# GRU over 256 time steps with output projection and residual add

A Trainium2 kernel in raw Bass, and a series of changes to it. Each change is traced through the code, then its result is given.

Each pass of the loop covers four time steps, two chunks of two steps, and the chunks alternate over halves of r_ps and c_ps and over the pairs z_ps and y_ps. The scalar engine seeds PSUM columns with biases, the tensor engine accumulates input products for the next chunk and recurrent products for the current step onto those seeds, and sigmoid and tanh read the sums. The vector engine forms r*h, z*h, (1-z)*c and the new state, and adds the residual rows to y_ps. The tensor engine starts part of the next reset gate early, from zh_sb and u_sb, because the new state is their sum. The sync engine reloads xt_sb and moves residual and output rows, and counting semaphores order all engines.

## The reference

~~~python
import numpy as np
import jax
import jax.numpy as jnp
def _softmax(x, axis=-1):
    return jax.nn.softmax(x, axis=axis)
def _gelu(x):
    return jax.nn.gelu(x, approximate=True)
def _silu(x):
    return jax.nn.silu(x)
def _sigmoid(x):
    return jax.nn.sigmoid(x)
def _layernorm(x, axis=-1, eps=1e-05):
    m = jnp.mean(x, axis=axis, keepdims=True)
    v = jnp.var(x, axis=axis, keepdims=True)
    return (x - m) / jnp.sqrt(v + eps)
def _scatter_add(tgt, idx, src, axis=0):
    return tgt.at[idx].add(src)
def _segment_sum(src, seg, n):
    return jax.ops.segment_sum(src, seg, n)
kernel_name = 'mk_cond_resid_d1_seqx_r4_8652c8'
def setup_inputs(seed: int=0):
    np.random.seed(seed)
    _w = jnp.asarray
    def _rec_inputs():
        import jax
        import jax.numpy as jnp
        _rk = jax.random.key(seed)
        x = 0.0001044 + 1 * jax.random.normal(jax.random.fold_in(_rk, 1), (32, 256, 256), jnp.float32)
        _lenS = 256 - jax.random.randint(jax.random.fold_in(_rk, 7), (32,), 0, max(1, 256 // 4) + 1, jnp.int32)
        _lenS2 = 256 - jax.random.randint(jax.random.fold_in(_rk, 8), (32,), 0, max(1, 256 // 4) + 1, jnp.int32)
        cond_1024 = 0.00141218 + 0.997886 * jax.random.normal(jax.random.fold_in(_rk, 11), (32, 256), jnp.float32)
        return (x, cond_1024)
    x, cond_1024 = _rec_inputs()
    def _L0_cond_setup():
        import jax, jax.numpy as jnp
        import numpy as np
        B, T, C = (64, 128, 256)
        key = jax.random.key(seed)
        ks = jax.random.split(key, 17)
        s_in = 1.0 / np.sqrt(C)
        def lin(kw, kb, fan_in):
            s = 1.0 / np.sqrt(fan_in)
            W = jax.random.uniform(kw, (C, fan_in), jnp.float32, -s, s)
            b = jax.random.uniform(kb, (C,), jnp.float32, -s, s)
            return (W, b)
        Wxz, bxz = lin(ks[0], ks[1], C)
        Whz, bhz = lin(ks[2], ks[3], C)
        Wxr, bxr = lin(ks[4], ks[5], C)
        Whr, bhr = lin(ks[6], ks[7], C)
        Wxh, bxh = lin(ks[8], ks[9], C)
        Whh, bhh = lin(ks[10], ks[11], C)
        Whq, bhq = lin(ks[12], ks[13], C)
        X = jax.random.normal(ks[14], (B, T, C), jnp.float32)
        h0 = jax.random.normal(ks[15], (B, C), jnp.float32)
        return {'X': X, 'h0': h0, 'Wxz': Wxz, 'bxz': bxz, 'Whz': Whz, 'bhz': bhz, 'Wxr': Wxr, 'bxr': bxr, 'Whr': Whr, 'bhr': bhr, 'Wxh': Wxh, 'bxh': bxh, 'Whh': Whh, 'bhh': bhh, 'Whq': Whq, 'bhq': bhq}
    _L0_cond_all = _L0_cond_setup()
    _L0_cond_in = {k: v for k, v in _L0_cond_all.items() if k in ('Wxz', 'bxz', 'Whz', 'bhz', 'Wxr', 'bxr', 'Whr', 'bhr', 'Wxh', 'bxh', 'Whh', 'bhh', 'Whq', 'bhq')}
    del _L0_cond_all
    return {'x': x, 'cond_1024': cond_1024, 'L0_cond_Wxz': _L0_cond_in['Wxz'], 'L0_cond_bxz': _L0_cond_in['bxz'], 'L0_cond_Whz': _L0_cond_in['Whz'], 'L0_cond_bhz': _L0_cond_in['bhz'], 'L0_cond_Wxr': _L0_cond_in['Wxr'], 'L0_cond_bxr': _L0_cond_in['bxr'], 'L0_cond_Whr': _L0_cond_in['Whr'], 'L0_cond_bhr': _L0_cond_in['bhr'], 'L0_cond_Wxh': _L0_cond_in['Wxh'], 'L0_cond_bxh': _L0_cond_in['bxh'], 'L0_cond_Whh': _L0_cond_in['Whh'], 'L0_cond_bhh': _L0_cond_in['bhh'], 'L0_cond_Whq': _L0_cond_in['Whq'], 'L0_cond_bhq': _L0_cond_in['bhq']}
def reference(x, cond_1024, L0_cond_Wxz, L0_cond_bxz, L0_cond_Whz, L0_cond_bhz, L0_cond_Wxr, L0_cond_bxr, L0_cond_Whr, L0_cond_bhr, L0_cond_Wxh, L0_cond_bxh, L0_cond_Whh, L0_cond_bhh, L0_cond_Whq, L0_cond_bhq):
    import jax
    import jax.numpy as jnp
    def _L0_cond_ref(X, h0, Wxz, bxz, Whz, bhz, Wxr, bxr, Whr, bhr, Wxh, bxh, Whh, bhh, Whq, bhq):
        import jax, jax.numpy as jnp
        import numpy as np
        B, T, C = (64, 128, 256)
        Xz = jnp.einsum('btc,hc->tbh', X, Wxz) + bxz
        Xr = jnp.einsum('btc,hc->tbh', X, Wxr) + bxr
        Xh = jnp.einsum('btc,hc->tbh', X, Wxh) + bxh
        def step(H, xs):
            xz, xr, xh = xs
            Z = jax.nn.sigmoid(xz + H @ Whz.T + bhz)
            R = jax.nn.sigmoid(xr + H @ Whr.T + bhr)
            H_tilda = jnp.tanh(xh + R * H @ Whh.T + bhh)
            H_new = Z * H + (1.0 - Z) * H_tilda
            Y = H_new @ Whq.T + bhq
            return (H_new, Y)
        _, Ys = jax.lax.scan(step, h0, (Xz, Xr, Xh))
        return jnp.transpose(Ys, (1, 0, 2))
    x = x + _L0_cond_ref(x, cond_1024, L0_cond_Wxz, L0_cond_bxz, L0_cond_Whz, L0_cond_bhz, L0_cond_Wxr, L0_cond_bxr, L0_cond_Whr, L0_cond_bhr, L0_cond_Wxh, L0_cond_bxh, L0_cond_Whh, L0_cond_bhh, L0_cond_Whq, L0_cond_bhq)
    return x
_drawn_inputs = setup_inputs
def setup_inputs(seed=0):
    import zlib
    import numpy as np
    out = dict(_drawn_inputs(seed))
    spreads = {}
    factors = {'L0_cond_bxz': 21.65,
     'L0_cond_Whz': 3.845,
     'L0_cond_bhz': 23.279,
     'L0_cond_Wxr': 8.0,
     'L0_cond_bxr': 64.0,
     'L0_cond_Whr': 40.972,
     'L0_cond_bhr': 64.0,
     'L0_cond_bxh': 3.155,
     'L0_cond_bhh': 3.53}
    for name, (base, spread) in spreads.items():
        noise = np.random.default_rng([zlib.crc32(name.encode()), seed]).standard_normal(out[name].shape)
        drawn = base * np.exp(spread * noise) if base else spread * noise
        out[name] = jnp.asarray(drawn.astype(out[name].dtype))
    for name, factor in factors.items():
        out[name] = (out[name] * factor).astype(out[name].dtype)
    return out
~~~

## The kernel

This version passes the check below.

~~~python
import concourse.bass as bass
from concourse import mybir
from contextlib import ExitStack
B = 32
T = 256
C = 256
P = 128
K = C // P
NQ = P // B
CS = 2
NC = T // CS
W = CS * B
SLOTS = 2 * CS
NIT = NC // 2
PAD = 2
DMA = 16
R, N, Z = range(3)
ROUNDS = 24
WCOLS = 192
AHEAD = [((1, 0),)] + [((0, 0), (1, 0), (1, 1))] * (SLOTS - 1)
def gru_kernel(nc, xt, xr, h0t, wx, whz, whr, whh, whq, bxh, bq, out):
    fp32 = mybir.dt.float32
    bf16 = mybir.dt.bfloat16
    ALU = mybir.AluOpType
    ACT = mybir.ActivationFunctionType
    ctx = ExitStack()
    with ctx:
        def sb(name, shape, dt=fp32):
            return ctx.enter_context(nc.sbuf_tensor(name, shape, dt))
        def banks(name, n):
            return ctx.enter_context(nc.psum_tensor(name, [P, n, 512], fp32))
        def sem(name):
            return ctx.enter_context(nc.semaphore(name))
        wx_sb = sb("wx_sb", [P, 3, K, C])
        whz_sb = sb("whz_sb", [P, K, C])
        whr_sb = sb("whr_sb", [P, K, C])
        whh_sb = sb("whh_sb", [P, K, C])
        whq_sb = sb("whq_sb", [P, K, C])
        bxh_sb = sb("bxh_sb", [P, 2, K, 3])
        b_sb = sb("b_sb", [P, K, 3])
        bq_sb = sb("bq_sb", [P, P])
        ones_sb = sb("ones_sb", [P, WCOLS], bf16)
        act_warm = sb("act_warm", [1, 1])
        res_seen = sb("res_seen", [1, 1])
        xt_sb = sb("xt_sb", [P, 2, K, W])
        xres_sb = sb("xres_sb", [P, 2, P])
        o_sb = sb("o_sb", [P, 2, P])
        h_sb = sb("h_sb", [P, K, SLOTS, B])
        r_sb = sb("r_sb", [P, K, B])
        rh_sb = sb("rh_sb", [P, K, B])
        z_sb = sb("z_sb", [P, K, B])
        zh_sb = sb("zh_sb", [P, K, B])
        c_sb = sb("c_sb", [P, K, B])
        u_sb = sb("u_sb", [P, K, B])
        r_ps = banks("r_ps", K)
        c_ps = banks("c_ps", K)
        z_ps = [banks(f"z_ps{p}", 1) for p in range(2)]
        y_ps = [banks(f"y_ps{p}", 1) for p in range(2)]
        s_wx = [sem(f"s_wx{gate}") for gate in (R, N, Z)]
        s_whz = sem("s_whz")
        s_whr = sem("s_whr")
        s_whh = sem("s_whh")
        s_whq = sem("s_whq")
        s_b = sem("s_b")
        s_bq = sem("s_bq")
        s_init = sem("s_init")
        s_xt = [sem(f"s_xt{p}") for p in range(2)]
        s_rows = [sem(f"s_rows{p}") for p in range(2)]
        s_ones = sem("s_ones")
        s_warm = sem("s_warm")
        s_bias = sem("s_bias")
        s_seed0 = sem("s_seed0")
        s_seed_r = sem("s_seed_r")
        s_seed_c = sem("s_seed_c")
        s_seed_z = sem("s_seed_z")
        s_seed_y = sem("s_seed_y")
        s_xt_used = sem("s_xt_used")
        s_r_ps = [sem(f"s_r_ps{o}") for o in range(K)]
        s_z_ps = sem("s_z_ps")
        s_c_ps = [sem(f"s_c_ps{o}") for o in range(K)]
        s_y_ps = sem("s_y_ps")
        s_r = [sem(f"s_r{o}") for o in range(K)]
        s_z = sem("s_z")
        s_c = [sem(f"s_c{o}") for o in range(K)]
        s_rh = [sem(f"s_rh{k}") for k in range(K)]
        s_u = [sem(f"s_u{k}") for k in range(K)]
        s_h = [sem(f"s_h{k}") for k in range(K)]
        s_zh = sem("s_zh")
        s_res = sem("s_res")
        block = ctx.enter_context(nc.Block())
        @block.sync
        def _(sp):
            sp.dma_start(xt_sb[:, 0], xt[PAD]).then_inc(s_xt[0], DMA)
            for gate in (R, N, Z):
                sp.dma_start(wx_sb[:, gate], wx[gate]).then_inc(s_wx[gate], DMA)
            sp.dma_start(xt_sb[:, 1], xt[PAD + 1]).then_inc(s_xt[1], DMA)
            sp.dma_start(bq_sb[:], bq).then_inc(s_bq, DMA)
            sp.dma_start(whq_sb[:], whq).then_inc(s_whq, DMA)
            for p in range(2):
                sp.dma_start(xres_sb[:, p], xr[p]).then_inc(s_rows[p], DMA)
            with sp.Fori(0, NIT) as i:
                for p in range(2):
                    c = i * 2 + p
                    sp.wait_ge(s_xt_used, c + 1)
                    sp.dma_start(xt_sb[:, p], xt[c + 2 + PAD]).then_inc(s_xt[p], DMA)
                    sp.wait_ge(s_res, c * CS + 2 * CS)
                    sp.dma_start(out[c], o_sb[:, p]).then_inc(s_rows[p], DMA)
                    sp.dma_start(xres_sb[:, p], xr[c + PAD]).then_inc(s_rows[p], DMA)
            for p in range(2):
                sp.wait_ge(s_res, (NC + p + 2) * CS)
                sp.dma_start(out[NC + p], o_sb[:, p]).then_inc(s_rows[p], DMA)
            for p in range(2):
                sp.wait_ge(s_xt[p], DMA * (NIT + 1))
                sp.wait_ge(s_rows[p], DMA * 2 * (NIT + 1))
        @block.scalar
        def _(act):
            act.dma_start(bxh_sb[:], bxh).then_inc(s_b, DMA)
            act.dma_start(h_sb[:, :, SLOTS - 1], h0t).then_inc(s_init, DMA)
            act.dma_start(whr_sb[:], whr).then_inc(s_whr, DMA)
            act.dma_start(whz_sb[:], whz).then_inc(s_whz, DMA)
            act.dma_start(whh_sb[:], whh).then_inc(s_whh, DMA)
            act.wait_ge(s_ones, 1)
            nc.scalar.activation(act_warm[:], ones_sb[0:1, 0:1], ACT.Sigmoid)
            def seed(ps, gate):
                return nc.scalar.copy(ps, b_sb[:, :, gate:gate + 1].to_broadcast([P, K, W]))
            def z_view(p):
                return z_ps[p][:, 0, 0:K * W].rearrange("p (o c) -> p o c", o=K)
            def seed_y(p):
                return nc.scalar.copy(y_ps[p][:, 0, 0:P], bq_sb[:])
            act.wait_ge(s_bias, 1)
            act.wait_ge(s_warm, 1)
            seed(r_ps[:, :, 0:W], R).then_inc(s_seed0, 1)
            seed(c_ps[:, :, 0:W], N).then_inc(s_seed0, 1)
            seed(c_ps[:, :, W:2 * W], N).then_inc(s_seed_c, CS)
            seed(z_view(0), Z).then_inc(s_seed0, 1)
            seed(z_view(1), Z).then_inc(s_seed_z, CS)
            act.wait_ge(s_warm, 2)
            act.wait_ge(s_bq, DMA)
            act.wait_ge(s_whq, DMA)
            seed_y(1).then_inc(s_seed_y, CS)
            with act.Fori(0, NIT) as i:
                for u in range(SLOTS):
                    t = i * SLOTS + u
                    p, s = divmod(u, CS)
                    here = slice(B * u, B * u + B)
                    for o in range(K):
                        act.wait_ge(s_r_ps[o], t + 1)
                        nc.scalar.activation(r_sb[:, o], r_ps[:, o, here], ACT.Sigmoid).then_inc(s_r[o], 1)
                    if s == 0:
                        seed(r_ps[:, :, W * (1 - p):W * (1 - p) + W], R).then_inc(s_seed_r, CS)
                    act.wait_ge(s_z_ps, t + 1)
                    nc.scalar.activation(z_sb[:], z_view(p)[:, :, B * s:B * s + B], ACT.Sigmoid).then_inc(s_z, 1)
                    if s == CS - 1:
                        act.wait_ge(s_res, t + CS)
                        seed_y(p).then_inc(s_seed_y, CS)
                    for o in range(K):
                        act.wait_ge(s_c_ps[o], t + 1)
                        nc.scalar.activation(c_sb[:, o], c_ps[:, o, here], ACT.Tanh).then_inc(s_c[o], 1)
                    if s == CS - 1:
                        act.wait_ge(s_xt[p], (i + 2) * DMA)
                        for o in range(K):
                            act.wait_ge(s_c[o], t + 1)
                        seed(c_ps[:, :, W * p:W * p + W], N).then_inc(s_seed_c, CS)
                        seed(z_view(p), Z).then_inc(s_seed_z, CS)
        @block.vector
        def _(dve):
            nc.vector.memset(ones_sb[:], 1.0).then_inc(s_ones, 1)
            dve.wait_ge(s_b, DMA)
            nc.vector.tensor_tensor(b_sb[:], bxh_sb[:, 0], bxh_sb[:, 1], ALU.add).then_inc(s_bias, 1)
            dve.wait_ge(s_init, DMA)
            for k in range(K):
                nc.vector.memset(u_sb[:, k], 0.0).then_inc(s_u[k], 1)
                nc.vector.memset(h_sb[:, k, CS], 0.0).then_inc(s_h[k], 1)
            nc.vector.memset(res_seen[:], 0.0).then_inc(s_res, CS)
            def residual(p, chunk, row_dmas):
                dve.wait_ge(s_rows[p], row_dmas)
                dve.wait_ge(s_y_ps, chunk + PAD + 1)
                nc.vector.tensor_tensor(o_sb[:, p], y_ps[p][:, 0, 0:P], xres_sb[:, p], ALU.add).then_inc(s_res, CS)
            with dve.Fori(0, NIT) as i:
                for u in range(SLOTS):
                    t = i * SLOTS + u
                    p, s = divmod(u, CS)
                    old = h_sb[:, :, (u - 1) % SLOTS]
                    new = h_sb[:, :, u]
                    for k in range(K):
                        dve.wait_ge(s_r[k], t + 1)
                        if u > 0:
                            dve.wait_ge(s_h[k], t + 1)
                        nc.vector.tensor_tensor(rh_sb[:, k], r_sb[:, k], old[:, k], ALU.mult).then_inc(s_rh[k], 1)
                    dve.wait_ge(s_z, t + 1)
                    nc.vector.tensor_tensor(zh_sb[:], z_sb[:], old, ALU.mult).then_inc(s_zh, 1)
                    for k in range(K):
                        dve.wait_ge(s_c[k], t + 1)
                        nc.vector.scalar_tensor_tensor(u_sb[:, k], z_sb[:, k], 1.0, c_sb[:, k],
                                                       ALU.subtract, ALU.mult, reverse0=True).then_inc(s_u[k], 1)
                    dve.wait_ge(s_zh, t + 1)
                    for k in range(K):
                        dve.wait_ge(s_u[k], t + 2)
                        nc.vector.tensor_tensor(new[:, k], zh_sb[:, k], u_sb[:, k], ALU.add).then_inc(s_h[k], 1)
                    if s == 0:
                        residual(p, i * 2 + p - PAD, i * (2 * DMA) + DMA)
            for p in range(2):
                residual(p, NC + p - PAD, NIT * (2 * DMA) + DMA)
        @block.tensor
        def _(pe):
            def mm(ps, weights, moving, start=False, **kw):
                return nc.tensor.matmul(ps, weights, moving, start=start, stop=False, skip_group_check=True, **kw)
            def columns(ps, cols, w, k, o, moving, start=False):
                for j in range(NQ):
                    last = mm(ps[B * j:B * j + B, cols], w[:, k, P * o + B * j:P * o + B * j + B], moving,
                              start=start, tile_position=(0, B * j))
                return last
            def x_piece(p, gate, piece):
                o, k = divmod(piece, K)
                if gate == Z:
                    ps, cols = z_ps[p][:, 0], slice(W * o, W * o + W)
                else:
                    ps, cols = (r_ps if gate == R else c_ps)[:, o], slice(W * p, W * p + W)
                return columns(ps, cols, wx_sb[:, gate], k, o, xt_sb[:, p, k])
            def y_piece(p, k):
                for j in range(NQ):
                    half, step = divmod(j, CS)
                    last = mm(y_ps[p][B * j:B * j + B, 0, 0:P], h_sb[:, k, CS * p + step], whq_sb[:, k, P * half:P * half + P],
                              tile_position=(0, B * j))
                return last
            def r_part(u, k, o, moving):
                return columns(r_ps[:, o], slice(B * u, B * u + B), whr_sb, k, o, moving)
            warm_banks = [ps[:, o] for ps in (r_ps, c_ps) for o in range(K)]
            warm_banks += [ps[p][:, 0] for ps in (z_ps, y_ps) for p in range(2)]
            pe.wait_ge(s_ones, 1)
            for ps in warm_banks:
                warm = mm(ps[:, 0:P], ones_sb[:, 0:P], ones_sb[:, 0:P], start=True)
            warm.then_inc(s_warm, 1)
            spare = y_ps[1][:, 0, 2 * P:2 * P + WCOLS]
            for n in range(ROUNDS):
                for j in range(NQ):
                    warm = mm(spare[B * j:B * j + B], ones_sb[:, B * j:B * j + B], ones_sb[:], start=True,
                              tile_position=(0, B * j))
                if n == ROUNDS - 2:
                    warm.then_inc(s_y_ps, 1)
            warm.then_inc(s_warm, 1)
            pe.wait_ge(s_xt[0], DMA)
            for gate in (R, N, Z):
                pe.wait_ge(s_seed0, gate + 1)
                if gate == N:
                    pe.wait_ge(s_seed_c, CS)
                pe.wait_ge(s_wx[gate], DMA)
                for o in range(K):
                    for k in range(K):
                        ps = z_ps[0][:, 0, W * o:W * o + W] if gate == Z else (r_ps if gate == R else c_ps)[:, o, 0:W]
                        last = mm(ps, wx_sb[:, gate, k, P * o:P * o + P], xt_sb[:, 0, k])
            last.then_inc(s_xt_used, 1)
            pe.wait_ge(s_whr, DMA)
            pe.wait_ge(s_init, DMA)
            for k, o in AHEAD[0]:
                r_part(0, k, o, h_sb[:, k, SLOTS - 1])
            pe.wait_ge(s_whz, DMA)
            pe.wait_ge(s_whh, DMA)
            pe.wait_ge(s_xt[1], DMA)
            with pe.Fori(0, NIT) as i:
                for u in range(SLOTS):
                    t = i * SLOTS + u
                    p, s = divmod(u, CS)
                    q = 1 - p
                    old = h_sb[:, :, (u - 1) % SLOTS]
                    pieces = (2 * s, 2 * s + 1)
                    if u == 0:
                        pe.wait_ge(s_u[1], t + 1)
                        r_part(u, 1, 0, u_sb[:, 1])
                        pe.wait_ge(s_h[0], t + 1)
                        r_part(u, 0, 0, old[:, 0]).then_inc(s_r_ps[0], 1)
                        r_part(u, 0, 1, old[:, 0])
                        pe.wait_ge(s_h[1], t + 1)
                        r_part(u, 1, 1, old[:, 1]).then_inc(s_r_ps[1], 1)
                    else:
                        pe.wait_ge(s_u[0], t + 1)
                        r_part(u, 0, 0, u_sb[:, 0])
                        pe.wait_ge(s_u[1], t + 1)
                        r_part(u, 1, 0, u_sb[:, 1]).then_inc(s_r_ps[0], 1)
                        r_part(u, 1, 1, u_sb[:, 1])
                        pe.wait_ge(s_h[0], t + 1)
                        r_part(u, 0, 1, old[:, 0]).then_inc(s_r_ps[1], 1)
                    if s == 0:
                        pe.wait_ge(s_seed_c, t + 1)
                    x_piece(q, N, pieces[0])
                    if u > 0:
                        pe.wait_ge(s_h[1], t + 1)
                    for o in range(K):
                        for k in range(K):
                            z_mm = columns(z_ps[p][:, 0], slice(W * o + B * s, W * o + B * s + B), whz_sb, k, o, old[:, k])
                    z_mm.then_inc(s_z_ps, 1)
                    x_piece(q, N, pieces[1])
                    if s == 0:
                        pe.wait_ge(s_seed_z, t + 1)
                    x_piece(q, Z, pieces[0])
                    for k in range(K):
                        pe.wait_ge(s_rh[k], t + 1)
                        for o in range(K):
                            c_mm = columns(c_ps[:, o], slice(B * u, B * u + B), whh_sb, k, o, rh_sb[:, k])
                            if k == K - 1:
                                c_mm.then_inc(s_c_ps[o], 1)
                    x_piece(q, Z, pieces[1])
                    if s == 0:
                        pe.wait_ge(s_seed_r, t + 1)
                    for piece in pieces:
                        x_mm = x_piece(q, R, piece)
                    if s == CS - 1:
                        x_mm.then_inc(s_xt_used, 1)
                    pe.wait_ge(s_zh, t + 1)
                    for k, o in AHEAD[(u + 1) % SLOTS]:
                        r_part((u + 1) % SLOTS, k, o, zh_sb[:, k])
                    if s == 0:
                        pe.wait_ge(s_seed_y, t + 1)
                    y_mm = y_piece(q, s)
                    if s == CS - 1:
                        y_mm.then_inc(s_y_ps, 1)
            pe.wait_ge(s_seed_y, T + 1)
            for k in range(K):
                pe.wait_ge(s_h[k], T + 1)
            for k in range(K):
                y_mm = y_piece(1, k)
            y_mm.then_inc(s_y_ps, 1)
def kernel(x, cond_1024, L0_cond_Wxz, L0_cond_bxz, L0_cond_Whz, L0_cond_bhz, L0_cond_Wxr, L0_cond_bxr,
           L0_cond_Whr, L0_cond_bhr, L0_cond_Wxh, L0_cond_bxh, L0_cond_Whh, L0_cond_bhh, L0_cond_Whq,
           L0_cond_bhq):
    import numpy as np
    import concourse.bacc as bacc
    from concourse.bass_utils import run_bass_kernel_spmd
    def contraction_first(w):
        return np.asarray(w).T.reshape(K, P, C).transpose(1, 0, 2)
    x = np.asarray(x)
    def gate_biases(*b):
        return np.stack([np.asarray(v) for v in b]).reshape(3, K, P).transpose(2, 1, 0)
    chunks = x.transpose(2, 1, 0).reshape(K, P, NC, W).transpose(2, 1, 0, 3)
    rows = x.reshape(B, NC, CS, K, P).transpose(1, 3, 2, 0, 4).reshape(NC, P, P)
    arrays = {
        "xt": np.pad(chunks, ((PAD, PAD), (0, 0), (0, 0), (0, 0))),
        "xr": np.pad(rows, ((PAD, 0), (0, 0), (0, 0))),
        "h0t": np.asarray(cond_1024).T.reshape(K, P, B).transpose(1, 0, 2),
        "wx": np.stack([contraction_first(w) for w in (L0_cond_Wxr, L0_cond_Wxh, L0_cond_Wxz)]),
        "whz": contraction_first(L0_cond_Whz),
        "whr": contraction_first(L0_cond_Whr),
        "whh": contraction_first(L0_cond_Whh),
        "whq": contraction_first(L0_cond_Whq),
        "bxh": np.stack([gate_biases(L0_cond_bxr, L0_cond_bxh, L0_cond_bxz),
                         gate_biases(L0_cond_bhr, L0_cond_bhh, L0_cond_bhz)], axis=1),
        "bq": np.repeat(np.asarray(L0_cond_bhq).reshape(K, P), CS * B, axis=0),
    }
    nc = bacc.Bacc("TRN2", target_bir_lowering=False, num_devices=1)
    args, feed = [], {}
    for name, a in arrays.items():
        a = np.ascontiguousarray(a)
        feed[f"in_{name}_dram"] = a
        args.append(nc.dram_tensor(f"in_{name}_dram", a.shape, mybir.dt.from_np(a.dtype),
                                   kind="ExternalInput").ap())
    args.append(nc.dram_tensor("out_dram", (NC + PAD, P, P), mybir.dt.float32, kind="ExternalOutput").ap())
    gru_kernel(nc, *args)
    r = run_bass_kernel_spmd(nc, [feed], core_ids=[0])
    rows = r.results[0]["out_dram"][PAD:]
    return rows.reshape(NC, K, CS, B, P).transpose(3, 0, 2, 1, 4).reshape(B, T, C)
~~~

## The check

Each version is built for the chip and then run in the instruction-level simulator with its race detector on. The run must end, and the outputs must be finite and agree with the reference within bounds. A version can fail by a data race (a PSUM bank conflict among them), a semaphore race, a deadlock, NaN or inf, wrong values, a read of memory that it has not written, or a refusal by the build. The simulator fills memory that was never written with NaN and refuses most reads of bytes that still belong to an earlier tile.

## Change 1, to the kernel above

~~~diff
--- before.py
+++ after.py
@@ -133,7 +133,7 @@
             seed(c_ps[:, :, 0:W], N).then_inc(s_seed0, 1)
             seed(c_ps[:, :, W:2 * W], N).then_inc(s_seed_c, CS)
             seed(z_view(0), Z).then_inc(s_seed0, 1)
-            seed(z_view(1), Z).then_inc(s_seed_z, CS)
+            seed(z_view(1), Z).then_inc(s_seed_z, 1)
             act.wait_ge(s_warm, 2)
             act.wait_ge(s_bq, DMA)
             act.wait_ge(s_whq, DMA)
@@ -148,20 +148,21 @@
                         nc.scalar.activation(r_sb[:, o], r_ps[:, o, here], ACT.Sigmoid).then_inc(s_r[o], 1)
                     if s == 0:
                         seed(r_ps[:, :, W * (1 - p):W * (1 - p) + W], R).then_inc(s_seed_r, CS)
+                    else:
+                        act.wait_ge(s_res, t + CS)
+                        seed_y(p).then_inc(s_seed_y, CS)
                     act.wait_ge(s_z_ps, t + 1)
                     nc.scalar.activation(z_sb[:], z_view(p)[:, :, B * s:B * s + B], ACT.Sigmoid).then_inc(s_z, 1)
                     if s == CS - 1:
-                        act.wait_ge(s_res, t + CS)
-                        seed_y(p).then_inc(s_seed_y, CS)
+                        act.wait_ge(s_xt[p], (i + 2) * DMA)
+                        seed(z_view(p), Z).then_inc(s_seed_z, CS)
                     for o in range(K):
                         act.wait_ge(s_c_ps[o], t + 1)
                         nc.scalar.activation(c_sb[:, o], c_ps[:, o, here], ACT.Tanh).then_inc(s_c[o], 1)
                     if s == CS - 1:
-                        act.wait_ge(s_xt[p], (i + 2) * DMA)
                         for o in range(K):
                             act.wait_ge(s_c[o], t + 1)
                         seed(c_ps[:, :, W * p:W * p + W], N).then_inc(s_seed_c, CS)
-                        seed(z_view(p), Z).then_inc(s_seed_z, CS)
         @block.vector
         def _(dve):
             nc.vector.memset(ones_sb[:], 1.0).then_inc(s_ones, 1)
@@ -254,63 +255,66 @@
             pe.wait_ge(s_init, DMA)
             for k, o in AHEAD[0]:
                 r_part(0, k, o, h_sb[:, k, SLOTS - 1])
+            pe.wait_ge(s_seed_z, 1)
             pe.wait_ge(s_whz, DMA)
             pe.wait_ge(s_whh, DMA)
             pe.wait_ge(s_xt[1], DMA)
-            with pe.Fori(0, NIT) as i:
+            with pe.Fori(1, T + 1, SLOTS) as first:
                 for u in range(SLOTS):
-                    t = i * SLOTS + u
+                    done = first + u if u else first
                     p, s = divmod(u, CS)
                     q = 1 - p
                     old = h_sb[:, :, (u - 1) % SLOTS]
-                    pieces = (2 * s, 2 * s + 1)
                     if u == 0:
-                        pe.wait_ge(s_u[1], t + 1)
+                        pe.wait_ge(s_u[1], done)
                         r_part(u, 1, 0, u_sb[:, 1])
-                        pe.wait_ge(s_h[0], t + 1)
+                        pe.wait_ge(s_h[0], done)
                         r_part(u, 0, 0, old[:, 0]).then_inc(s_r_ps[0], 1)
                         r_part(u, 0, 1, old[:, 0])
-                        pe.wait_ge(s_h[1], t + 1)
+                        pe.wait_ge(s_h[1], done)
                         r_part(u, 1, 1, old[:, 1]).then_inc(s_r_ps[1], 1)
                     else:
-                        pe.wait_ge(s_u[0], t + 1)
+                        pe.wait_ge(s_u[0], done)
                         r_part(u, 0, 0, u_sb[:, 0])
-                        pe.wait_ge(s_u[1], t + 1)
+                        pe.wait_ge(s_u[1], done)
                         r_part(u, 1, 0, u_sb[:, 1]).then_inc(s_r_ps[0], 1)
                         r_part(u, 1, 1, u_sb[:, 1])
-                        pe.wait_ge(s_h[0], t + 1)
+                        pe.wait_ge(s_h[0], done)
                         r_part(u, 0, 1, old[:, 0]).then_inc(s_r_ps[1], 1)
                     if s == 0:
-                        pe.wait_ge(s_seed_c, t + 1)
-                    x_piece(q, N, pieces[0])
+                        x_piece(q, Z, 0)
+                    else:
+                        x_piece(q, N, 1)
                     if u > 0:
-                        pe.wait_ge(s_h[1], t + 1)
+                        pe.wait_ge(s_h[1], done)
                     for o in range(K):
                         for k in range(K):
                             z_mm = columns(z_ps[p][:, 0], slice(W * o + B * s, W * o + B * s + B), whz_sb, k, o, old[:, k])
                     z_mm.then_inc(s_z_ps, 1)
-                    x_piece(q, N, pieces[1])
-                    if s == 0:
-                        pe.wait_ge(s_seed_z, t + 1)
-                    x_piece(q, Z, pieces[0])
-                    for k in range(K):
-                        pe.wait_ge(s_rh[k], t + 1)
+                    if s == 0:
+                        x_piece(q, Z, 1)
+                        pe.wait_ge(s_seed_c, done)
+                        x_piece(q, N, 0)
+                    else:
+                        x_piece(q, N, 2)
+                        x_piece(q, N, 3)
+                    for k in range(K):
+                        pe.wait_ge(s_rh[k], done)
                         for o in range(K):
                             c_mm = columns(c_ps[:, o], slice(B * u, B * u + B), whh_sb, k, o, rh_sb[:, k])
                             if k == K - 1:
                                 c_mm.then_inc(s_c_ps[o], 1)
-                    x_piece(q, Z, pieces[1])
-                    if s == 0:
-                        pe.wait_ge(s_seed_r, t + 1)
-                    for piece in pieces:
+                    x_piece(q, Z, CS + s)
+                    if s == 0:
+                        pe.wait_ge(s_seed_r, done)
+                    for piece in (2 * s, 2 * s + 1):
                         x_mm = x_piece(q, R, piece)
                     if s == CS - 1:
                         x_mm.then_inc(s_xt_used, 1)
-                    pe.wait_ge(s_zh, t + 1)
+                    pe.wait_ge(s_zh, done)
                     for k, o in AHEAD[(u + 1) % SLOTS]:
                         r_part((u + 1) % SLOTS, k, o, zh_sb[:, k])
-                    if s == 0:
-                        pe.wait_ge(s_seed_y, t + 1)
+                    pe.wait_ge(s_seed_y if s == 0 else s_seed_z, done)
                     y_mm = y_piece(q, s)
                     if s == CS - 1:
                         y_mm.then_inc(s_y_ps, 1)
~~~

The change moves seed_y and the z seed earlier in the scalar engine's step, reorders the N and Z input pieces, and recounts the tensor loop and s_seed_z. Two things are to be checked: whether s_seed_z places each seed of z_view(p) after its last sigmoid read and before its next Z piece, and whether every input piece lands once, on seeded columns from a loaded xt_sb.

The first seed(z_view(1), Z) adds 1 to s_seed_z and each odd step adds CS = 2. At t = 1 the tensor engine waits for s_seed_z at 2 before y_piece, so it passes at 3, after that step's seed of z_view(0). The Z pieces for those columns come at t = 2, so this side is ordered.

On the scalar engine, step 1 runs the Sigmoid on columns 32 to 63 of each half of z_view(0), then `act.wait_ge(s_xt[p], (i + 2) * DMA)`, then `seed(z_view(p), Z)`. s_xt[0] reaches 32 from a reload that needs only s_xt_used at 1, raised before the loop. The waits on s_c[o] now stand after this seed, and the engine never waits for s_z. Nothing holds the seed's write to z_ps[0] until the Sigmoid's read has finished.

Per chunk, Z gets 0, 1, 2 at s == 0 and 3 at s == 1; N gets 0, then 1, 2, 3; R gets two a step. The s_xt[p] wait precedes both seeds, so the second place holds. The unordered overwrite in step 1 is a data race.

Verdict: it fails with a data race.

Result: the version failed with a data race.

~~~text
RaceCondition: Single-core race (core 0)
WRITE(z_ps0) without proper synchronization with prior op READ(z_ps0) which is Activation instruction #22, but this WRITE is only synchronized with Activation instructions through #18.
Prior Instruction I-181 : ACT Activation wait:S[s_z_ps]>=R[Activation_tmp_170] out=[dt.float32@z_sb_set:[[64, 128], [1, 64]]] in=[dt.float32@z_ps0_set+32:[[512, 128], [64, 2], [1, 32]], 0, 1, 0] func=ActivationFunctionType.Sigmoid  update:S[s_z]++1
Current Instruction I-187 : ACT TensorCopy out=[dt.float32@z_ps0_set:[[512, 128], [1, 128]]] in=[dt.float32@b_sb_set+2:[[6, 128], [3, 2], [0, 64]]]  update:S[s_seed_z]+=2
~~~

## Change 2, to the kernel above

~~~diff
--- before.py
+++ after.py
@@ -133,7 +133,7 @@
             seed(c_ps[:, :, 0:W], N).then_inc(s_seed0, 1)
             seed(c_ps[:, :, W:2 * W], N).then_inc(s_seed_c, CS)
             seed(z_view(0), Z).then_inc(s_seed0, 1)
-            seed(z_view(1), Z).then_inc(s_seed_z, CS)
+            seed(z_view(1), Z).then_inc(s_seed_z, 1)
             act.wait_ge(s_warm, 2)
             act.wait_ge(s_bq, DMA)
             act.wait_ge(s_whq, DMA)
@@ -148,20 +148,21 @@
                         nc.scalar.activation(r_sb[:, o], r_ps[:, o, here], ACT.Sigmoid).then_inc(s_r[o], 1)
                     if s == 0:
                         seed(r_ps[:, :, W * (1 - p):W * (1 - p) + W], R).then_inc(s_seed_r, CS)
+                    else:
+                        act.wait_ge(s_res, t + CS)
+                        seed_y(p).then_inc(s_seed_y, CS)
                     act.wait_ge(s_z_ps, t + 1)
                     nc.scalar.activation(z_sb[:], z_view(p)[:, :, B * s:B * s + B], ACT.Sigmoid).then_inc(s_z, 1)
                     if s == CS - 1:
-                        act.wait_ge(s_res, t + CS)
-                        seed_y(p).then_inc(s_seed_y, CS)
+                        act.wait_ge(s_xt[p], (i + 2) * DMA)
+                        seed(z_view(p), Z).then_inc(s_seed_z, CS)
                     for o in range(K):
                         act.wait_ge(s_c_ps[o], t + 1)
                         nc.scalar.activation(c_sb[:, o], c_ps[:, o, here], ACT.Tanh).then_inc(s_c[o], 1)
                     if s == CS - 1:
-                        act.wait_ge(s_xt[p], (i + 2) * DMA)
                         for o in range(K):
                             act.wait_ge(s_c[o], t + 1)
                         seed(c_ps[:, :, W * p:W * p + W], N).then_inc(s_seed_c, CS)
-                        seed(z_view(p), Z).then_inc(s_seed_z, CS)
         @block.vector
         def _(dve):
             nc.vector.memset(ones_sb[:], 1.0).then_inc(s_ones, 1)
@@ -257,60 +258,62 @@
             pe.wait_ge(s_whz, DMA)
             pe.wait_ge(s_whh, DMA)
             pe.wait_ge(s_xt[1], DMA)
-            with pe.Fori(0, NIT) as i:
+            with pe.Fori(1, T + 1, SLOTS) as first:
                 for u in range(SLOTS):
-                    t = i * SLOTS + u
+                    done = first + u if u else first
                     p, s = divmod(u, CS)
                     q = 1 - p
                     old = h_sb[:, :, (u - 1) % SLOTS]
-                    pieces = (2 * s, 2 * s + 1)
                     if u == 0:
-                        pe.wait_ge(s_u[1], t + 1)
+                        pe.wait_ge(s_u[1], done)
                         r_part(u, 1, 0, u_sb[:, 1])
-                        pe.wait_ge(s_h[0], t + 1)
+                        pe.wait_ge(s_h[0], done)
                         r_part(u, 0, 0, old[:, 0]).then_inc(s_r_ps[0], 1)
                         r_part(u, 0, 1, old[:, 0])
-                        pe.wait_ge(s_h[1], t + 1)
+                        pe.wait_ge(s_h[1], done)
                         r_part(u, 1, 1, old[:, 1]).then_inc(s_r_ps[1], 1)
                     else:
-                        pe.wait_ge(s_u[0], t + 1)
+                        pe.wait_ge(s_u[0], done)
                         r_part(u, 0, 0, u_sb[:, 0])
-                        pe.wait_ge(s_u[1], t + 1)
+                        pe.wait_ge(s_u[1], done)
                         r_part(u, 1, 0, u_sb[:, 1]).then_inc(s_r_ps[0], 1)
                         r_part(u, 1, 1, u_sb[:, 1])
-                        pe.wait_ge(s_h[0], t + 1)
+                        pe.wait_ge(s_h[0], done)
                         r_part(u, 0, 1, old[:, 0]).then_inc(s_r_ps[1], 1)
                     if s == 0:
-                        pe.wait_ge(s_seed_c, t + 1)
-                    x_piece(q, N, pieces[0])
+                        x_piece(p, Z, 3).then_inc(s_xt_used, 1)
+                    else:
+                        x_piece(q, N, 2)
                     if u > 0:
-                        pe.wait_ge(s_h[1], t + 1)
+                        pe.wait_ge(s_h[1], done)
                     for o in range(K):
                         for k in range(K):
                             z_mm = columns(z_ps[p][:, 0], slice(W * o + B * s, W * o + B * s + B), whz_sb, k, o, old[:, k])
                     z_mm.then_inc(s_z_ps, 1)
-                    x_piece(q, N, pieces[1])
-                    if s == 0:
-                        pe.wait_ge(s_seed_z, t + 1)
-                    x_piece(q, Z, pieces[0])
-                    for k in range(K):
-                        pe.wait_ge(s_rh[k], t + 1)
+                    if s == 0:
+                        x_piece(q, Z, 1)
+                        pe.wait_ge(s_seed_c, done)
+                        x_piece(q, N, 0)
+                    else:
+                        x_piece(q, N, 2)
+                        x_piece(q, N, 3)
+                    for k in range(K):
+                        pe.wait_ge(s_rh[k], done)
                         for o in range(K):
                             c_mm = columns(c_ps[:, o], slice(B * u, B * u + B), whh_sb, k, o, rh_sb[:, k])
                             if k == K - 1:
                                 c_mm.then_inc(s_c_ps[o], 1)
-                    x_piece(q, Z, pieces[1])
-                    if s == 0:
-                        pe.wait_ge(s_seed_r, t + 1)
-                    for piece in pieces:
+                    x_piece(q, Z, CS + s)
+                    if s == 0:
+                        pe.wait_ge(s_seed_r, done)
+                    for piece in (2 * s, 2 * s + 1):
                         x_mm = x_piece(q, R, piece)
                     if s == CS - 1:
                         x_mm.then_inc(s_xt_used, 1)
-                    pe.wait_ge(s_zh, t + 1)
+                    pe.wait_ge(s_zh, done)
                     for k, o in AHEAD[(u + 1) % SLOTS]:
                         r_part((u + 1) % SLOTS, k, o, zh_sb[:, k])
-                    if s == 0:
-                        pe.wait_ge(s_seed_y, t + 1)
+                    pe.wait_ge(s_seed_y if s == 0 else s_seed_z, done)
                     y_mm = y_piece(q, s)
                     if s == CS - 1:
                         y_mm.then_inc(s_y_ps, 1)
~~~

The change moves the scalar engine's y and z seeds earlier, counts the tensor loop from one, and gives a new order of input pieces with a second s_xt_used increment. Two things are to be checked: whether each N and Z piece of every chunk is accumulated exactly once, and whether s_xt_used and s_seed_z still order the xt_sb reloads and the z_ps seeds against the tensor engine's accesses.

For a chunk handled as q, step s == 0 issues Z 1, N 0 and Z 2; step s == 1 issues N 2 twice, N 3 and Z 3. As p the chunk then gets Z 3 again. Z 0 and N 1 are absent, and Z 3 and N 2 are added twice. This gives wrong sums, which only a comparison after the end would show.

Before the loop, all four Z pieces of chunk 0 are issued and `last.then_inc(s_xt_used, 1)` raises s_xt_used to 1. That meets `sp.wait_ge(s_xt_used, c + 1)` for c = 0, and the sync engine starts reloading xt_sb[:, 0] with chunk 2. In step 0 the tensor engine then issues `x_piece(p, Z, 3)` with p = 0, which reads xt_sb[:, 0, 1]. Its only wait on that buffer was s_xt[0] at 16; the reload takes s_xt[0] to 32.

Reload and read are unordered, a data race in the first step. `x_piece(q, Z, 1)` also lacks an s_seed_z wait in that step, but stands after the z products and is met later.

Verdict: it fails with a data race.

Result: the version failed with a data race.

~~~text
RaceCondition: Single-core race (core 0)
READ(xt_sb) without proper synchronization with prior op WRITE(xt_sb) that updates s_xt0 to 32, but this READ only waited on s_xt0 >= 16. The prior op is SDMA packets on HWDGE queue of SP (qSPDynamicHW) engines 0,1,2,3,4,5,6,7,8,9,10,11,12,13,14,15 (#9 on engine 0).
Prior Instruction I-77 :  SP DMACopy out=[dt.float32@xt_sb_set:[[256, 128], [1, 128]], R64[SP_bcreg0_lo:SP_bcreg0_hi]] in=[dt.float32@in_xt_dram_set:R[SP_tmp_75][[128, 128], [1, 128]], R64[SP_bcreg0_lo:SP_bcreg0_hi]] queue=qSPDynamicHW mode=Copy oob_is_err=True cce_op=AluOpType.bypass single_packet=False ant_dge_precooked=True  update:S[s_xt0]+=16
[cut]
~~~

## Change 3, to the kernel above

~~~diff
--- before.py
+++ after.py
@@ -133,7 +133,7 @@
             seed(c_ps[:, :, 0:W], N).then_inc(s_seed0, 1)
             seed(c_ps[:, :, W:2 * W], N).then_inc(s_seed_c, CS)
             seed(z_view(0), Z).then_inc(s_seed0, 1)
-            seed(z_view(1), Z).then_inc(s_seed_z, CS)
+            seed(z_view(1), Z).then_inc(s_seed_z, 1)
             act.wait_ge(s_warm, 2)
             act.wait_ge(s_bq, DMA)
             act.wait_ge(s_whq, DMA)
@@ -150,18 +150,19 @@
                         seed(r_ps[:, :, W * (1 - p):W * (1 - p) + W], R).then_inc(s_seed_r, CS)
                     act.wait_ge(s_z_ps, t + 1)
                     nc.scalar.activation(z_sb[:], z_view(p)[:, :, B * s:B * s + B], ACT.Sigmoid).then_inc(s_z, 1)
-                    if s == CS - 1:
-                        act.wait_ge(s_res, t + CS)
+                    if s == 0:
+                        act.wait_ge(s_res, t + 2 * CS)
                         seed_y(p).then_inc(s_seed_y, CS)
+                    else:
+                        act.wait_ge(s_xt[p], (i + 2) * DMA)
+                        seed(z_view(p), Z).then_inc(s_seed_z, CS)
                     for o in range(K):
                         act.wait_ge(s_c_ps[o], t + 1)
                         nc.scalar.activation(c_sb[:, o], c_ps[:, o, here], ACT.Tanh).then_inc(s_c[o], 1)
                     if s == CS - 1:
-                        act.wait_ge(s_xt[p], (i + 2) * DMA)
                         for o in range(K):
                             act.wait_ge(s_c[o], t + 1)
                         seed(c_ps[:, :, W * p:W * p + W], N).then_inc(s_seed_c, CS)
-                        seed(z_view(p), Z).then_inc(s_seed_z, CS)
         @block.vector
         def _(dve):
             nc.vector.memset(ones_sb[:], 1.0).then_inc(s_ones, 1)
@@ -254,63 +255,66 @@
             pe.wait_ge(s_init, DMA)
             for k, o in AHEAD[0]:
                 r_part(0, k, o, h_sb[:, k, SLOTS - 1])
+            pe.wait_ge(s_seed_z, 1)
             pe.wait_ge(s_whz, DMA)
             pe.wait_ge(s_whh, DMA)
             pe.wait_ge(s_xt[1], DMA)
-            with pe.Fori(0, NIT) as i:
+            with pe.Fori(1, T + 1, SLOTS) as first:
                 for u in range(SLOTS):
-                    t = i * SLOTS + u
+                    done = first + u if u else first
                     p, s = divmod(u, CS)
                     q = 1 - p
                     old = h_sb[:, :, (u - 1) % SLOTS]
-                    pieces = (2 * s, 2 * s + 1)
                     if u == 0:
-                        pe.wait_ge(s_u[1], t + 1)
+                        pe.wait_ge(s_u[1], done)
                         r_part(u, 1, 0, u_sb[:, 1])
-                        pe.wait_ge(s_h[0], t + 1)
+                        pe.wait_ge(s_h[0], done)
                         r_part(u, 0, 0, old[:, 0]).then_inc(s_r_ps[0], 1)
                         r_part(u, 0, 1, old[:, 0])
-                        pe.wait_ge(s_h[1], t + 1)
+                        pe.wait_ge(s_h[1], done)
                         r_part(u, 1, 1, old[:, 1]).then_inc(s_r_ps[1], 1)
                     else:
-                        pe.wait_ge(s_u[0], t + 1)
+                        pe.wait_ge(s_u[0], done)
                         r_part(u, 0, 0, u_sb[:, 0])
-                        pe.wait_ge(s_u[1], t + 1)
+                        pe.wait_ge(s_u[1], done)
                         r_part(u, 1, 0, u_sb[:, 1]).then_inc(s_r_ps[0], 1)
                         r_part(u, 1, 1, u_sb[:, 1])
-                        pe.wait_ge(s_h[0], t + 1)
+                        pe.wait_ge(s_h[0], done)
                         r_part(u, 0, 1, old[:, 0]).then_inc(s_r_ps[1], 1)
                     if s == 0:
-                        pe.wait_ge(s_seed_c, t + 1)
-                    x_piece(q, N, pieces[0])
+                        x_piece(q, Z, 0)
+                    else:
+                        x_piece(q, N, 1)
                     if u > 0:
-                        pe.wait_ge(s_h[1], t + 1)
+                        pe.wait_ge(s_h[1], done)
                     for o in range(K):
                         for k in range(K):
                             z_mm = columns(z_ps[p][:, 0], slice(W * o + B * s, W * o + B * s + B), whz_sb, k, o, old[:, k])
                     z_mm.then_inc(s_z_ps, 1)
-                    x_piece(q, N, pieces[1])
-                    if s == 0:
-                        pe.wait_ge(s_seed_z, t + 1)
-                    x_piece(q, Z, pieces[0])
-                    for k in range(K):
-                        pe.wait_ge(s_rh[k], t + 1)
+                    if s == 0:
+                        x_piece(q, Z, 1)
+                        pe.wait_ge(s_seed_c, done)
+                        x_piece(q, N, 0)
+                    else:
+                        x_piece(q, N, 2)
+                        x_piece(q, N, 3)
+                    for k in range(K):
+                        pe.wait_ge(s_rh[k], done)
                         for o in range(K):
                             c_mm = columns(c_ps[:, o], slice(B * u, B * u + B), whh_sb, k, o, rh_sb[:, k])
                             if k == K - 1:
                                 c_mm.then_inc(s_c_ps[o], 1)
-                    x_piece(q, Z, pieces[1])
-                    if s == 0:
-                        pe.wait_ge(s_seed_r, t + 1)
-                    for piece in pieces:
+                    x_piece(q, Z, CS + s)
+                    if s == 0:
+                        pe.wait_ge(s_seed_r, done)
+                    for piece in (2 * s, 2 * s + 1):
                         x_mm = x_piece(q, R, piece)
                     if s == CS - 1:
                         x_mm.then_inc(s_xt_used, 1)
-                    pe.wait_ge(s_zh, t + 1)
+                    pe.wait_ge(s_zh, done)
                     for k, o in AHEAD[(u + 1) % SLOTS]:
                         r_part((u + 1) % SLOTS, k, o, zh_sb[:, k])
-                    if s == 0:
-                        pe.wait_ge(s_seed_y, t + 1)
+                    pe.wait_ge(s_seed_y if s == 0 else s_seed_z, done)
                     y_mm = y_piece(q, s)
                     if s == CS - 1:
                         y_mm.then_inc(s_y_ps, 1)
~~~

The change moves seed_y to even steps and the z seed ahead of the tanh, reorders the input pieces, and recounts s_seed_z and the tensor loop. Two things are to be checked: whether s_res can reach t + 2 * CS before the tanh of the same step has run, and whether s_seed_z orders each seed of z_view(p) between its sigmoid read and the next Z piece.

In step 0 the scalar engine now runs `act.wait_ge(s_res, t + 2 * CS)`, a wait for 4, after the z Sigmoid and before both Tanh instructions. s_res holds 2, from the memset of res_seen. The next 2 come from residual(0, ...) at the end of the vector engine's step 0. That engine first meets `dve.wait_ge(s_c[k], t + 1)`, a wait for 1 with s_c[0] at 0, and s_c[0] is raised only by the Tanh behind the scalar engine's wait.

The circle closes: scalar waits for s_res, whose increment is behind the vector's wait for s_c[0], whose increment is behind the scalar's wait. The tensor engine ends step 0, then stops at u = 1 on s_u[0] for 2, holding 1.

For s_seed_z, the tensor engine's waits cover each seed before the next Z piece. At odd steps, however, the seed follows its Sigmoid with only an s_xt[p] wait between, so that read is not ordered before the write. That second fault lies in step 1, which the scalar engine never reaches.

Verdict: it deadlocks.

Result: the version deadlocked.

~~~text
DeadlockException: Deadlock detected!
simulate(): machine quiescent with 42 timeline(s) still parked — deadlock:
  core 0 I-168: parked on SemWait { wait: SyncWait { sync_type: semaphore, id: 141, ant_name: Some("s_res"), wait_mode: sem_ge_reg, wait_value: None, wait_reg: Some("Activation_tmp_166") }, receive_overhead_ns: 4 }
  core 0 I-256: parked on SemWait { wait: SyncWait { sync_type: semaphore, id: 132, ant_name: Some("s_c0"), wait_mode: sem_ge_reg, wait_value: None, wait_reg: Some("DVE_tmp_247") }, receive_overhead_ns: 7 }
  core 0 I-258: parked on DeviceAcquire { device: Engine { engine: DVE, component: WAIT_STAGE }, role: OTHER, parts: DeviceParts { mask: 65535, mode: 0 } }
  core 0 I-261: parked on DeviceAcquire { device: Engine { engine: DVE, component: WAIT_STAGE }, role: OTHER, parts: DeviceParts { mask: 65535, mode: 0 } }
[cut]
~~~

## Change 4, to the kernel above

~~~diff
--- before.py
+++ after.py
@@ -257,60 +257,60 @@
             pe.wait_ge(s_whz, DMA)
             pe.wait_ge(s_whh, DMA)
             pe.wait_ge(s_xt[1], DMA)
-            with pe.Fori(0, NIT) as i:
+            with pe.Fori(1, T + 1, SLOTS) as first:
                 for u in range(SLOTS):
-                    t = i * SLOTS + u
+                    done = first + u if u else first
                     p, s = divmod(u, CS)
                     q = 1 - p
                     old = h_sb[:, :, (u - 1) % SLOTS]
                     pieces = (2 * s, 2 * s + 1)
                     if u == 0:
-                        pe.wait_ge(s_u[1], t + 1)
+                        pe.wait_ge(s_u[1], done)
                         r_part(u, 1, 0, u_sb[:, 1])
-                        pe.wait_ge(s_h[0], t + 1)
+                        pe.wait_ge(s_h[0], done)
                         r_part(u, 0, 0, old[:, 0]).then_inc(s_r_ps[0], 1)
                         r_part(u, 0, 1, old[:, 0])
-                        pe.wait_ge(s_h[1], t + 1)
+                        pe.wait_ge(s_h[1], done)
                         r_part(u, 1, 1, old[:, 1]).then_inc(s_r_ps[1], 1)
                     else:
-                        pe.wait_ge(s_u[0], t + 1)
+                        pe.wait_ge(s_u[0], done)
                         r_part(u, 0, 0, u_sb[:, 0])
-                        pe.wait_ge(s_u[1], t + 1)
+                        pe.wait_ge(s_u[1], done)
                         r_part(u, 1, 0, u_sb[:, 1]).then_inc(s_r_ps[0], 1)
                         r_part(u, 1, 1, u_sb[:, 1])
-                        pe.wait_ge(s_h[0], t + 1)
+                        pe.wait_ge(s_h[0], done)
                         r_part(u, 0, 1, old[:, 0]).then_inc(s_r_ps[1], 1)
                     if s == 0:
-                        pe.wait_ge(s_seed_c, t + 1)
+                        pe.wait_ge(s_seed_c, done)
                     x_piece(q, N, pieces[0])
                     if u > 0:
-                        pe.wait_ge(s_h[1], t + 1)
+                        pe.wait_ge(s_h[1], done)
                     for o in range(K):
                         for k in range(K):
                             z_mm = columns(z_ps[p][:, 0], slice(W * o + B * s, W * o + B * s + B), whz_sb, k, o, old[:, k])
                     z_mm.then_inc(s_z_ps, 1)
                     x_piece(q, N, pieces[1])
                     if s == 0:
-                        pe.wait_ge(s_seed_z, t + 1)
+                        pe.wait_ge(s_seed_z, done)
                     x_piece(q, Z, pieces[0])
                     for k in range(K):
-                        pe.wait_ge(s_rh[k], t + 1)
+                        pe.wait_ge(s_rh[k], done)
                         for o in range(K):
                             c_mm = columns(c_ps[:, o], slice(B * u, B * u + B), whh_sb, k, o, rh_sb[:, k])
                             if k == K - 1:
                                 c_mm.then_inc(s_c_ps[o], 1)
                     x_piece(q, Z, pieces[1])
                     if s == 0:
-                        pe.wait_ge(s_seed_r, t + 1)
+                        pe.wait_ge(s_seed_r, done)
                     for piece in pieces:
                         x_mm = x_piece(q, R, piece)
                     if s == CS - 1:
                         x_mm.then_inc(s_xt_used, 1)
-                    pe.wait_ge(s_zh, t + 1)
+                    pe.wait_ge(s_zh, done)
                     for k, o in AHEAD[(u + 1) % SLOTS]:
                         r_part((u + 1) % SLOTS, k, o, zh_sb[:, k])
                     if s == 0:
-                        pe.wait_ge(s_seed_y, t + 1)
+                        pe.wait_ge(s_seed_y, done)
                     y_mm = y_piece(q, s)
                     if s == CS - 1:
                         y_mm.then_inc(s_y_ps, 1)
~~~

The change makes the tensor engine's loop register run from 1 to T + 1 in strides of SLOTS, and replaces each wait on t + 1 by one on done. Two things are to be checked: whether done equals the former t + 1 at every wait in all four slots, and whether the loop still makes NIT passes, so that the final waits on T + 1 are met.

`pe.Fori(1, T + 1, SLOTS)` gives first the values 1, 5, 9 up to 253, which is 4 * i + 1 for i from 0 to 63. The former wait value was t + 1 = 4 * i + u + 1. `done = first + u if u else first` gives first, first + 1, first + 2 and first + 3 in the four slots, the same numbers. Each wait on s_u, s_h, s_rh, s_zh and the four seed semaphores takes done where t + 1 stood. Slices, pieces and the AHEAD index use only u, p, s and q, so nothing else depended on i.

The trip count is (257 - 1) / 4 = 64 = NIT. Each step still raises s_r_ps[o], s_z_ps and s_c_ps[o] by one, to 256, as the scalar loop over Fori(0, NIT) needs. After the loop, s_h[k] reaches 1 + 256 = 257 = T + 1, and s_seed_y reaches 2 + 128 * 2 = 258. s_y_ps ends at 1 + 128 + 1 = 130, what the last residual asks for.

Verdict: it passes the check.

Result: the version passed the check.

## Change 5, on top of change 4

~~~diff
--- before.py
+++ after.py
@@ -133,7 +133,7 @@
             seed(c_ps[:, :, 0:W], N).then_inc(s_seed0, 1)
             seed(c_ps[:, :, W:2 * W], N).then_inc(s_seed_c, CS)
             seed(z_view(0), Z).then_inc(s_seed0, 1)
-            seed(z_view(1), Z).then_inc(s_seed_z, CS)
+            seed(z_view(1), Z).then_inc(s_seed_z, 1)
             act.wait_ge(s_warm, 2)
             act.wait_ge(s_bq, DMA)
             act.wait_ge(s_whq, DMA)
@@ -160,7 +160,7 @@
                         act.wait_ge(s_xt[p], (i + 2) * DMA)
                         for o in range(K):
                             act.wait_ge(s_c[o], t + 1)
-                        seed(c_ps[:, :, W * p:W * p + W], N).then_inc(s_seed_c, CS)
+                        seed(c_ps[:, :, W * p:W * p + W], N)
                         seed(z_view(p), Z).then_inc(s_seed_z, CS)
         @block.vector
         def _(dve):
@@ -243,13 +243,12 @@
             for gate in (R, N, Z):
                 pe.wait_ge(s_seed0, gate + 1)
                 if gate == N:
-                    pe.wait_ge(s_seed_c, CS)
+                    pe.wait_ge(s_seed_c, 1)
                 pe.wait_ge(s_wx[gate], DMA)
-                for o in range(K):
-                    for k in range(K):
-                        ps = z_ps[0][:, 0, W * o:W * o + W] if gate == Z else (r_ps if gate == R else c_ps)[:, o, 0:W]
-                        last = mm(ps, wx_sb[:, gate, k, P * o:P * o + P], xt_sb[:, 0, k])
-            last.then_inc(s_xt_used, 1)
+                for piece in range(K * K - (gate == Z)):
+                    o, k = divmod(piece, K)
+                    ps = z_ps[0][:, 0, W * o:W * o + W] if gate == Z else (r_ps if gate == R else c_ps)[:, o, 0:W]
+                    mm(ps, wx_sb[:, gate, k, P * o:P * o + P], xt_sb[:, 0, k])
             pe.wait_ge(s_whr, DMA)
             pe.wait_ge(s_init, DMA)
             for k, o in AHEAD[0]:
@@ -263,7 +262,6 @@
                     p, s = divmod(u, CS)
                     q = 1 - p
                     old = h_sb[:, :, (u - 1) % SLOTS]
-                    pieces = (2 * s, 2 * s + 1)
                     if u == 0:
                         pe.wait_ge(s_u[1], done)
                         r_part(u, 1, 0, u_sb[:, 1])
@@ -281,31 +279,33 @@
                         pe.wait_ge(s_h[0], done)
                         r_part(u, 0, 1, old[:, 0]).then_inc(s_r_ps[1], 1)
                     if s == 0:
-                        pe.wait_ge(s_seed_c, done)
-                    x_piece(q, N, pieces[0])
+                        x_piece(p, Z, 3).then_inc(s_xt_used, 1)
+                    else:
+                        x_piece(q, N, 2)
                     if u > 0:
                         pe.wait_ge(s_h[1], done)
                     for o in range(K):
                         for k in range(K):
                             z_mm = columns(z_ps[p][:, 0], slice(W * o + B * s, W * o + B * s + B), whz_sb, k, o, old[:, k])
                     z_mm.then_inc(s_z_ps, 1)
-                    x_piece(q, N, pieces[1])
                     if s == 0:
                         pe.wait_ge(s_seed_z, done)
-                    x_piece(q, Z, pieces[0])
+                        x_piece(q, N, 0)
+                        x_piece(q, N, 1)
+                    else:
+                        x_piece(q, N, 3)
+                        x_piece(q, Z, 1)
                     for k in range(K):
                         pe.wait_ge(s_rh[k], done)
                         for o in range(K):
                             c_mm = columns(c_ps[:, o], slice(B * u, B * u + B), whh_sb, k, o, rh_sb[:, k])
                             if k == K - 1:
                                 c_mm.then_inc(s_c_ps[o], 1)
-                    x_piece(q, Z, pieces[1])
+                    x_piece(q, Z, 2 * s)
                     if s == 0:
                         pe.wait_ge(s_seed_r, done)
-                    for piece in pieces:
-                        x_mm = x_piece(q, R, piece)
-                    if s == CS - 1:
-                        x_mm.then_inc(s_xt_used, 1)
+                    for piece in (2 * s, 2 * s + 1):
+                        x_piece(q, R, piece)
                     pe.wait_ge(s_zh, done)
                     for k, o in AHEAD[(u + 1) % SLOTS]:
                         r_part((u + 1) % SLOTS, k, o, zh_sb[:, k])
~~~

The change defers each chunk's Z piece 3 to that chunk's first step, moves the s_xt_used increment there, and drops the loop's s_seed_c signal and wait. Two things are to be checked: whether the s_seed_z wait also guarantees a finished c_ps seed before the N pieces, and whether Z piece 3 is added once per chunk before the sigmoid and before xt_sb[:, p] is reloaded.

s_seed_z starts with 1 from seed(z_view(1), Z) and gains 2 at each odd step, so at t = 2m the wait for done = 2m + 1 is met only by m loop seeds, the last at t = 2m - 1. There the c_ps seed stands directly before the z seed on the scalar engine. The Trainium skill's page "PSUM — Partial Sum Buffer" calls ScalarE's queue strict FIFO and has an engine's semaphore update fire on completion, so the z seed's signal also covers the c_ps seed. At t = 0 the value 1 stands behind both initial c_ps seeds. N 0 and N 1 follow this wait.

Before the loop, Z gets pieces 0 to 2. In the loop, chunk q gets Z 0 at s == 0 and Z 1, Z 2 at s == 1, and `x_piece(p, Z, 3)` follows once in its own first step, ahead of the z products that raise s_z_ps. The same matmul takes s_xt_used to c + 1 at t = 2c, exactly what the reload of xt_sb[:, p] waits for. R and earlier Z reads of chunk c precede it.

Verdict: it passes the check.

Result: the version passed the check.
